# Graph message-passing layer followed by five gated recurrent steps over nodes

A Trainium2 kernel in raw Bass, and a series of changes to it. Each change is traced through the code, then its result is given.

The kernel first normalises 50000 node rows, 49920 of them in 65 blocks, then processes 196 edge tiles in 49 quads of four tiles, and then runs five recurrent steps over nodes and edge slots. `pipeline` gives each engine a list of bodies with lags, so that in step `s` a body works on block or quad `s - lag`; the first and last steps are unrolled and the middle is a loop. The sync engine loads and stores through small rings such as `nring`, the gpsimd engine gathers rows by index, the tensor engine transposes and multiplies into banks of `ps`, and the scalar and vector engines evacuate and normalise. Order between engines comes only from semaphores: `Steps` counts the marks of a body, and every DMA adds 16 to the semaphore given to it. Inside one engine the order of the list is the order of issue, so a wait in one body also holds back every body behind it.

## The inputs

The reference program's inputs, by name, type and shape:

~~~text
x: float32 [50000, 64]
src: int32 [25000]
dst: int32 [25000]
edge_attr_64: float32 [25000, 64]
edge_type_4: int32 [25000]
L0_gnn_W_msg_w: float32 [64, 128]
L0_gnn_W_msg_b: float32 [64]
L0_gnn_W_apply_w: float32 [64, 128]
L0_gnn_W_apply_b: float32 [64]
L1_gnn_W: float32 [4, 64, 64]
L1_gnn_b: float32 [4, 64]
L1_gnn_w_ih: float32 [192, 64]
L1_gnn_w_hh: float32 [192, 64]
L1_gnn_b_ih: float32 [192]
L1_gnn_b_hh: float32 [192]
~~~

## The kernel

This version passes the check below. Parts that the changes do not touch are left out, as marked.

~~~python
import concourse.bass as bass
from concourse import mybir
from contextlib import ExitStack
F32 = mybir.dt.float32
I32 = mybir.dt.int32
BF16 = mybir.dt.bfloat16
U8 = mybir.dt.uint8
ALU = mybir.AluOpType
ACT = mybir.ActivationFunctionType
AX = mybir.AxisListType
P = 128
N = 50000
E = 25000
D = 64
NT = 4
STEPS = 5
EPS = 1e-5
ET = -(-E // P)
Q = 4
NQ = ET // Q
R = 7
NR = NQ // R
BT = N // P
NB = P * BT
TAIL = N - NB
G = 6
NG = BT // G
H = 2 * Q
HL = BT - H * (NQ - 1)
X_RING = 5
ROWS = NB + P * ET
SKIP = 1000000
TAIL_P = E % P
def flat(ap):
    return ap.rearrange("p a b -> p (a b)")
def pipeline(eng, n, lags, back=2, tail=0):
    deep = max(lag for lag, _ in lags)
    for s in range(deep + back):
        for lag, body in lags:
            if s >= lag:
                body(s - lag)
    with eng.Fori(deep + back, n - tail) as s:
        for lag, body in lags:
            body(s - lag)
    for s in range(n - tail, n + deep):
        for lag, body in lags:
            if s - lag < n:
                body(s - lag)
class Steps:
    def __init__(self, sem, per):
        self.sem, self.per = sem, per
    def begin(self, eng, it):
        self.eng, self.it, self.done = eng, it, 0
    def mark(self, ins):
        self.done += 1
        assert self.done <= self.per
        ins.then_inc(self.sem, 1)
    def link(self, ins):
        self.mark(ins)
        self.eng.wait_ge(self.sem, self.per * self.it + self.done)
    def end(self):
        assert self.done == self.per, (self.done, self.per)
    def wait(self, eng, it, k=None):
        if isinstance(it, int) and it < 0:
            return
        eng.wait_ge(self.sem, self.per * it + (self.per if k is None else k))
def program(nc, x, edge_attr, dst_col, dst_next, dst_row, prev_last, src_col, slot_node, type_col,
            wm_t, bm, wa_t, ba, wl_t, bl, wih_t, whh_t, bih, bhh, out):
    ctx = ExitStack()
    with ctx:
        def sb(name, shape, dt=F32):
            return ctx.enter_context(nc.sbuf_tensor(name, shape, dt))
        def sem(name):
            return ctx.enter_context(nc.semaphore(name))
        node_row = nc.dram_tensor("node_row", [N, 1], I32, kind="Internal").ap()
        h0_tab = nc.dram_tensor("h0_tab", [N, D], F32, kind="Internal").ap()
        x1_tab = nc.dram_tensor("x1_tab", [ROWS, D], F32, kind="Internal").ap()
        state = [nc.dram_tensor(f"state{k}", [ROWS, D], F32, kind="Internal").ap() for k in range(STEPS)]
        def node_part(tab):
            return tab[0:NB, :].rearrange("(p t) d -> p (t d)", t=BT)
        def slot_part(tab):
            return tab[NB:ROWS, :].rearrange("(p t) d -> p (t d)", t=ET)
# ... lines 83 to 145 left out
        def carve(at, width):
            return shared[:, at * D:(at + width) * D]
        def tiles(ap, n):
            return ap.rearrange("p (n d) -> p n d", n=n)
# ... lines 150 to 156 left out
        ps = ctx.enter_context(nc.psum_tensor("ps", [P, 8, 512], F32))
# ... lines 158 to 199 left out
        s_held = sem("s_held")
        def hold(eng):
            eng.sem_inc(s_held, 1)
        def gates_a():
            return ps[:, 4:6, :].rearrange("p a (t c) -> p (a t) c", c=4 * D)
        def gates_b():
            return ps[:, 6:8, :].rearrange("p a (t c) -> p (a t) c", c=4 * D)
# ... lines 207 to 209 left out
        def _(sp):
            def load(dst, src):
                consts.append(1)
                sp.dma_start(dst, src).then_inc(s_const, 16)
# ... lines 214 to 246 left out
            W = G * D
            x_v, h0_v = node_part(x), node_part(h0_tab)
            def b0_load(i):
                b0_vc.wait(sp, i - X_RING, 1)
                sp.dma_start(nring[:, bass.ds((i % X_RING) * W, W)], x_v[:, bass.ds(i * W, W)]).then_inc(b0_ld, 16)
            def b0_store_h0(i):
                b0_vb.wait(sp, i)
                sp.dma_start(h0_v[:, bass.ds(i * W, W)], flat(stage[:, :, :])).then_inc(b0_sth, 16)
            def b0_store_x1(i):
                b0_vc.wait(sp, i, 1)
                sp.dma_start(node_part(x1_tab)[:, bass.ds(i * W, W)], flat(x1b[:, :, :])).then_inc(b0_stx, 16)
            def b0_store_state(i):
                b0_vd.wait(sp, i)
                sp.dma_start(node_part(state[0])[:, bass.ds(i * W, W)], flat(hnew[:, 0:G, :])).then_inc(b0_sts, 16)
            def b0_arrived(s, n):
                if not isinstance(n, int) or n > 0:
                    sp.wait_ge(s, 16 * n)
                    hold(sp)
            pipeline(sp, NG, [(0, lambda i: b0_arrived(b0_ld, i)), (0, b0_load),
                              (2, lambda i: b0_arrived(b0_sth, i)), (2, b0_store_h0),
                              (4, lambda i: b0_arrived(b0_stx, i)), (4, b0_store_x1),
                              (5, lambda i: b0_arrived(b0_sts, i)), (5, b0_store_state)], back=7)
            C = R * Q * P
            def rows_in(r):
                if not isinstance(r, int) or r > 0:
                    sp.wait_ge(s_same, 2 * R * Q * r)
                sp.dma_start(drow[:, :], dst_row[:, bass.ds(r * C, C)].to_broadcast([P, C])).then_inc(s_drow, 16)
            rows_in(0)
            with sp.Fori(1, NR) as r:
                rows_in(r)
            V = Q * D
            def a0_load(i):
                a0_he.wait(sp, i - 4)
                sp.dma_start(nring[:, bass.ds((i % 4) * V, V)], edge_attr[:, bass.ds(i * V, V)]).then_inc(a0_ea, 16)
                sp.wait_ge(a0_ea, 16 * (i + 1))
                hold(sp)
            def a0_store_x1(i):
                a0_upd.wait(sp, i, 5)
                sp.dma_start(slot_part(x1_tab)[:, bass.ds(i * V, V)], flat(x1b[:, 0:Q, :])).then_inc(a0_stx, 16)
                sp.wait_ge(a0_stx, 16 * (i + 1))
                hold(sp)
            def a0_store(i):
                a0_vd.wait(sp, i)
                sp.dma_start(slot_part(state[0])[:, bass.ds(i * V, V)], h_slot[:, bass.ds(i * V, V)]).then_inc(a0_sts, 16)
                sp.wait_ge(a0_sts, 16 * (i + 1))
                hold(sp)
            sp.wait_ge(b0_sth, 16 * NG)
            b0_vd.wait(sp, NG - 1)
            pipeline(sp, NQ, [(0, a0_load), (3, a0_store_x1), (5, a0_store)], back=5)
            for k in range(STEPS):
                last = k == STEPS - 1
                src_t = node_part(state[k])
                dst_t = node_part(out if last else state[k + 1])
                if k == 0:
                    a0_he.wait(sp, NQ - 1)
                    sp.wait_ge(b0_sts, 16 * NG)
                    sp.wait_ge(b0_stx, 16 * NG)
                def cols(i):
                    w = (HL if isinstance(i, int) and i == NQ - 1 else H) * D
                    return bass.ds(i * H * D, w), w
                def b_load(i):
                    it = i + k * NQ
                    b_new.wait(sp, it - 4)
                    hold(sp)
                    c, w = cols(i)
                    sp.dma_start(nring[:, bass.ds((it % 4) * H * D, w)], src_t[:, c]).then_inc(b_ld, 16)
                    if last:
                        if not isinstance(i, int) or i >= 4:
                            sp.wait_ge(b_fin, i - 3)
                        sp.dma_start(xring_b[:, bass.ds((it % 4) * H * D, w)], node_part(x1_tab)[:, c]).then_inc(b_ld1, 16)
                        sp.wait_ge(b_ld1, 16 * (i + 1))
                    sp.wait_ge(b_ld, 16 * (it + 1))
                    hold(sp)
                def b_store(i):
                    it = i + k * NQ
                    if last:
                        sp.wait_ge(b_fin, i + 1)
                    else:
                        b_new.wait(sp, it)
                    c, w = cols(i)
                    sp.dma_start(dst_t[:, c], flat((fin if last else hnew)[:, :, :])[:, 0:w]).then_inc(b_st, 16)
                    sp.wait_ge(b_st, 16 * (it + 1))
                    hold(sp)
# ... lines 330 to 337 left out
            def f_load(i):
                if not isinstance(i, int):
                    sp.wait_ge(f_v, i - 3)
                sp.dma_start(nring[:, bass.ds((i % 4) * V, V)], slot_part(x1_tab)[:, bass.ds(i * V, V)]).then_inc(f_ld, 16)
                sp.wait_ge(f_ld, 16 * (i + 1))
                hold(sp)
# ... lines 344 to 347 left out
            for q in range(R):
                sp.wait_ge(f_sc[q], 16 * Q * NR)
        @block.gpsimd
        def _(pool):
            setup = [0]
            def mark(ins):
                setup[0] += 1
                ins.then_inc(s_setup, 1)
                pool.wait_ge(s_setup, setup[0])
# ... lines 357 to 381 left out
            T = R * Q
            pool.wait_ge(s_prep, 9)
            pool.wait_ge(s_minit, 32)
            def step(ins):
                ins.then_inc(s_pool, 1)
            with pool.Fori(0, NR) as r:
                step(pool.tensor_copy(idx_st[:, 0, :], own_idx[:, bass.ds(r * T, T)]))
                step(pool.tensor_copy(val_st[:, :], slot_row[:, bass.ds(r * T, T)]))
                pool.wait_ge(s_pool, 2 * r + 2)
                hold(pool)
                for t in range(T):
                    pool.indirect_dma_start(out=node_row[:, :],
                                            out_offset=bass.IndirectOffsetOnAxis(ap=idx_st[:, 0, t:t + 1], axis=0),
                                            in_=val_st[:, t:t + 1], in_offset=None,
                                            bounds_check=N - 1, oob_is_err=False).then_inc(s_mset, 16)
                pool.wait_ge(s_mset, 16 * T * (r + 1))
                hold(pool)
            with pool.Fori(0, NR) as r:
                step(pool.tensor_copy(idx_st[:, 0, :], src_i[:, bass.ds(r * T, T)]))
                pool.wait_ge(s_pool, 2 * NR + 2 * r + 1)
                hold(pool)
                for t in range(T):
                    pool.indirect_dma_start(out=val_st[:, t:t + 1], out_offset=None, in_=node_row[:, :],
                                            in_offset=bass.IndirectOffsetOnAxis(ap=idx_st[:, 0, t:t + 1], axis=0)
                                            ).then_inc(s_mget, 16)
                pool.wait_ge(s_mget, 16 * T * (r + 1))
                step(pool.tensor_copy(src_row[:, bass.ds(r * T, T)], val_st[:, :]))
                pool.wait_ge(s_pool, 2 * NR + 2 * r + 2)
                hold(pool)
            pool.dma_start(tail_now[TAIL_P:TAIL_P + TAIL, :], node_row[NB:N, :]).then_inc(s_tailnow, 16)
            pool.wait_ge(b0_sth, 16 * NG)
            pool.wait_ge(s_tail, 32)
            pool.wait_ge(s_same, 2 * ET)
            done = 4 * NR
            def a0_quad_in(r, q):
                i = r * R + q
                for j in range(Q):
                    t = q * Q + j
                    pool.indirect_dma_start(out=xring[:, t * D:(t + 1) * D], out_offset=None, in_=x[:, :],
                                            in_offset=bass.IndirectOffsetOnAxis(ap=idx_st[:, 0, t:t + 1], axis=0)
                                            ).then_inc(a0_g[q], 16)
                    pool.indirect_dma_start(out=ring[:, t * D:(t + 1) * D], out_offset=None, in_=h0_tab[:, :],
                                            in_offset=bass.IndirectOffsetOnAxis(ap=idx_st[:, 1, t:t + 1], axis=0)
                                            ).then_inc(a0_g[q], 16)
            def forward(sems, q, r, per, quad_sem):
                pool.wait_ge(sems[q], per * (r + 1))
                pool.sem_inc(quad_sem, 1)
            def a0_round(r):
                step(pool.tensor_copy(idx_st[:, 0, :], slot_i[:, bass.ds(r * T, T)]))
                step(pool.tensor_copy(idx_st[:, 1, :], src_i[:, bass.ds(r * T, T)]))
                pool.wait_ge(s_pool, done + 2 * r + 2)
                hold(pool)
                for q in range(R):
                    if not isinstance(r, int):
                        a0_upd.wait(pool, (r - 1) * R + q)
                        hold(pool)
                    a0_quad_in(r, q)
                    if q:
# ... lines 440 to 489 left out
            for q in range(R):
                pool.wait_ge(f_sc[q], 16 * Q * NR)
        @block.scalar
        def _(act):
            def copy(out_, in_):
                return nc.scalar.activation(out_, in_, ACT.Copy)
            def root(u, n, p=P):
                return nc.scalar.activation(ln_s[0:p, u, 3, 0:n], ln_s[0:p, u, 2, 0:n], ACT.Sqrt,
                                            bias=eps[0:p, :], scale=1.0 / D)
# ... lines 499 to 501 left out
            def square(u, n):
                return nc.scalar.activation(ln_q[:, u, 0:n, :], ln_c[:, u, 0:n, :], ACT.Square)
            def one(steps, it, ins):
                steps.begin(act, it)
                steps.mark(ins())
                steps.end()
            def b0_root1(i):
                b0_vd.wait(act, i, 1)
                one(b0_rt1, i, lambda: root(1, G))
            def b0_root0(i):
                b0_vb.wait(act, i, 1)
                one(b0_rt0, i, lambda: root(0, G))
            def b0_copy(i):
                b0_tr.wait(act, i)
                b0_mm.wait(act, i - 1)
                b0_ev.begin(act, i)
                b0_ev.mark(copy(hT[0:D, 0:3 * P], ps[0:D, 0, 0:3 * P]))
                b0_ev.mark(copy(hT[0:D, 3 * P:6 * P], ps[0:D, 1, 0:3 * P]))
                b0_ev.end()
            def b0_square1(i):
                b0_vc.wait(act, i)
                b0_vd.wait(act, i - 1, 1)
                one(b0_sq1, i, lambda: square(1, G))
            def b0_square0(i):
                b0_va.wait(act, i)
                b0_vb.wait(act, i - 1, 1)
                one(b0_sq0, i, lambda: square(0, G))
# ... lines 529 to 531 left out
            V = Q * D
            def a0_he_in(i):
                a0_he.begin(act, i)
                act.wait_ge(a0_quad, i + 1)
                a0_p0.wait(act, i - 1)
                a0_he.mark(copy(he[:, :, 0:D], tiles(ring[:, bass.ds((i % R) * V, V)], Q)))
                act.wait_ge(a0_ea, 16 * (i + 1))
                a0_he.mark(copy(he[:, :, D:2 * D], tiles(nring[:, bass.ds((i % 4) * V, V)], Q)))
                a0_he.end()
            def a0_copy(i):
                a0_p0.wait(act, i)
                a0_p1.wait(act, i - 1)
                one(a0_ev, i, lambda: copy(heT, ps[:, 0, :]))
            def a0_hi(i):
                a0_msg.wait(act, i, 1)
                a0_p2.wait(act, i - 1, 1)
                a0_cut.begin(act, i)
                a0_cut.mark(copy(parts[:, 0, :, 0:D], m[:, :, :]))
            def a0_mid(i):
                a0_msg.wait(act, i, 2)
                a0_cut.mark(copy(parts[:, 1, :, 0:D], mres[:, :, :]))
                a0_cut.end()
            def a0_root0(i):
                a0_vb.wait(act, i, 1)
                one(a0_rt0, i, lambda: root(0, Q))
            def a0_copy_h(i):
                a0_p2.wait(act, i)
                a0_p3.wait(act, i - 1)
                one(a0_evh, i, lambda: copy(hT[0:D, 0:Q * P], ps[0:D, 1, :]))
            def a0_root1(i):
                a0_vd.wait(act, i, 1)
                one(a0_rt1, i, lambda: root(1, Q))
            def a0_square0(i):
                a0_va.wait(act, i)
                a0_vb.wait(act, i - 1, 1)
                one(a0_sq0, i, lambda: square(0, Q))
            def a0_square1(i):
                a0_upd.wait(act, i)
                a0_vd.wait(act, i - 1, 1)
                one(a0_sq1, i, lambda: square(1, Q))
            pipeline(act, NQ, [(4, a0_root1), (1, a0_root0), (1, a0_hi), (1, a0_mid), (2, a0_copy_h),
                               (0, a0_he_in), (3, a0_square1), (0, a0_copy), (0, a0_square0)])
            a0_vd.wait(act, NQ - 1)
            for k in range(STEPS):
                at = lambda i: i + k * NQ
                def stage_nodes(i):
                    act.wait_ge(b_ld, 16 * (at(i) + 1))
                    b_tr.wait(act, at(i) - 1)
                    one(b_stg, at(i), lambda: copy(flat(stage_b), nring[:, bass.ds((at(i) % 4) * H * D, H * D)]))
                def copy_nodes(u):
                    def body(i):
                        b_tr.wait(act, at(i), u + 1)
                        b_gate.wait(act, at(i) - 1, u + 1)
                        if u == 0:
                            b_ev.begin(act, at(i))
                        b_ev.mark(copy(hT_b[0:D, u * Q * P:(u + 1) * Q * P], ps[0:D, 0, :]))
                    return body
                def sigmoid_nodes(u):
                    def body(i):
                        b_gate.wait(act, at(i), u + 1)
                        if u == 0:
                            b_sig.begin(act, at(i))
                            b_new.wait(act, at(i) - 1)
                        b_sig.mark(nc.scalar.activation(rz_b[:, u * Q:(u + 1) * Q, :], gates_b()[:, :, 0:2 * D], ACT.Sigmoid))
                    return body
                def tanh_nodes(i):
                    b_pre.wait(act, at(i))
                    b_new.wait(act, at(i) - 1)
                    one(b_tanh, at(i), lambda: nc.scalar.activation(flat(cn_b), flat(pre_b), ACT.Tanh))
                def stage_src(i):
                    act.wait_ge(a_quad, at(i) + 1)
                    a_tr.wait(act, at(i) - 1)
                    one(a_stg, at(i), lambda: copy(flat(stage[:, 0:Q, :]), ring[:, bass.ds((i % R) * V, V)]))
                def copy_src(i):
                    a_tr.wait(act, at(i))
                    a_mm.wait(act, at(i) - 1)
                    one(a_ev, at(i), lambda: copy(hT[0:D, 0:Q * P], ps[0:D, 0, :]))
                def type0(i):
                    a_mm.wait(act, at(i))
                    a_res.wait(act, at(i) - 1)
                    one(a_m0, at(i), lambda: copy(m[:, :, :], psf[:, 512:1536].rearrange("p (a t d) -> p a t d", t=NT, d=D)[:, :, 0, :]))
                def hi(i):
                    a_msg.wait(act, at(i))
                    a_agg.wait(act, at(i) - 1)
                    a_cut.begin(act, at(i))
                    a_cut.mark(copy(parts[:, 0, :, 0:D], m[:, :, :]))
                def mid(i):
                    a_res.wait(act, at(i), 1)
                    a_cut.mark(copy(parts[:, 1, :, 0:D], mres[:, :, :]))
                    a_cut.end()
                def stage_slots(i):
                    a_trh.wait(act, at(i) - 1)
                    one(a_stgh, at(i), lambda: copy(flat(stage2[:, :, :]), h_slot[:, bass.ds(i * V, V)]))
                def copy_slots(i):
                    a_trh.wait(act, at(i))
                    a_gate.wait(act, at(i) - 1)
                    one(a_evh, at(i), lambda: copy(stack[D:2 * D, :], ps[0:D, 0, :]))
                def sigmoid_slots(i):
                    a_gate.wait(act, at(i))
                    a_new.wait(act, at(i) - 1)
                    one(a_sig, at(i), lambda: nc.scalar.activation(rz[:, :, :], gates_a()[:, :, 0:2 * D], ACT.Sigmoid))
                def tanh_slots(i):
                    a_pre.wait(act, at(i))
                    one(a_tanh, at(i), lambda: nc.scalar.activation(flat(cn[:, :, :]), flat(pre[:, :, :]), ACT.Tanh))
                pipeline(act, NQ, [(2, hi), (2, stage_slots), (2, tanh_nodes), (2, mid), (3, sigmoid_slots),
                                   (2, copy_slots), (3, tanh_slots), (0, stage_nodes), (1, sigmoid_nodes(0)),
                                   (0, copy_nodes(0)), (0, stage_src), (1, type0), (0, copy_src),
                                   (1, sigmoid_nodes(1)), (0, copy_nodes(1))])
        @block.vector
        def _(dve):
            count = [0]
            def link(ins):
                count[0] += 1
                ins.then_inc(s_prep, 1)
                dve.wait_ge(s_prep, count[0])
            def ln_head(st, u, src, n, p=P):
                wide = lambda a: a.rearrange("p (n o) -> p n o", o=1).to_broadcast([p, n, D])
                st(nc.vector.tensor_reduce(ln_s[0:p, u, 0, 0:n], src, axis=AX.X, op=ALU.add))
                st(nc.vector.tensor_scalar(ln_s[0:p, u, 1, 0:n], ln_s[0:p, u, 0, 0:n], -1.0 / D, None, ALU.mult))
                st(nc.vector.tensor_tensor(ln_c[0:p, u, 0:n, :], src, wide(ln_s[0:p, u, 1, 0:n]), ALU.add))
                st(nc.vector.tensor_tensor(ln_q[0:p, u, 0:n, :], ln_c[0:p, u, 0:n, :], ln_c[0:p, u, 0:n, :], ALU.mult))
            def ln_sum(u, n, p=P):
                return nc.vector.tensor_reduce(ln_s[0:p, u, 2, 0:n], ln_q[0:p, u, 0:n, :], axis=AX.X, op=ALU.add)
            def ln_inv(u, n, p=P):
                return nc.vector.reciprocal(ln_s[0:p, u, 4, 0:n], ln_s[0:p, u, 3, 0:n])
            def ln_out(u, dst, n, p=P):
                wide = ln_s[0:p, u, 4, 0:n].rearrange("p (n o) -> p n o", o=1).to_broadcast([p, n, D])
                return nc.vector.scalar_tensor_tensor(dst, ln_c[0:p, u, 0:n, :], 0.0, wide, ALU.max, ALU.mult)
            dve.wait_ge(s_tail, 16)
            ln_head(link, 0, x1b[0:TAIL, 0:1, :], 1, TAIL)
# ... lines 662 to 683 left out
            W = G * D
            def ln_centre(st, u, src, n):
                wide = ln_s[:, u, 1, 0:n].rearrange("p (n o) -> p n o", o=1).to_broadcast([P, n, D])
                st.link(nc.vector.tensor_reduce(ln_s[:, u, 0, 0:n], src, axis=AX.X, op=ALU.add))
                st.link(nc.vector.tensor_scalar(ln_s[:, u, 1, 0:n], ln_s[:, u, 0, 0:n], -1.0 / D, None, ALU.mult))
                st.mark(nc.vector.tensor_tensor(ln_c[:, u, 0:n, :], src, wide, ALU.add))
            def xs(i):
                return tiles(nring[:, bass.ds((i % X_RING) * W, W)], G)
            def stored(s, i):
                if not isinstance(i, int) or i > 0:
                    dve.wait_ge(s, 16 * i)
            def b0_sum1(i):
                b0_vd.begin(dve, i)
                b0_sq1.wait(dve, i)
                b0_vd.mark(ln_sum(1, G))
            def b0_sum0(i):
                b0_vb.begin(dve, i)
                b0_sq0.wait(dve, i)
                b0_vb.mark(ln_sum(0, G))
            def b0_x1(i):
                b0_vc.begin(dve, i)
                b0_mm.wait(dve, i)
                stored(b0_stx, i)
                b0_vc.link(nc.vector.scalar_tensor_tensor(x1b, tiles(ps[:, 2, 0:W], G), 0.0, xs(i), ALU.max, ALU.add))
            def b0_out1(i):
                b0_rt1.wait(dve, i)
                b0_vd.link(ln_inv(1, G))
                stored(b0_sts, i)
                b0_vd.mark(ln_out(1, hnew[:, 0:G, :], G))
                b0_vd.end()
            def b0_out0(i):
                b0_rt0.wait(dve, i)
                b0_vb.link(ln_inv(0, G))
                b0_tr.wait(dve, i - 1)
                stored(b0_sth, i)
                b0_vb.mark(ln_out(0, stage[:, :, :], G))
                b0_vb.end()
            def b0_centre1(i):
                b0_vd.wait(dve, i - 1)
                b0_sq1.wait(dve, i - 1)
                ln_centre(b0_vc, 1, x1b, G)
                b0_vc.end()
            def b0_centre0(i):
                b0_va.begin(dve, i)
                dve.wait_ge(b0_ld, 16 * (i + 1))
                b0_vb.wait(dve, i - 1)
                ln_centre(b0_va, 0, xs(i), G)
                b0_va.end()
            pipeline(dve, NG, [(4, b0_sum1), (1, b0_sum0), (3, b0_x1), (4, b0_out1), (1, b0_out0),
                               (3, b0_centre1), (0, b0_centre0)])
            T = R * Q
            with dve.Fori(0, NR) as r:
                dve.wait_ge(s_drow, 16 * (r + 1))
                hold(dve)
                with dve.Fori(0, T) as t:
                    g = r * T + t
                    nc.vector.tensor_scalar(same[:, bass.ds(g * P, P)], drow[:, bass.ds(t * P, P)],
                                            dst_f[:, bass.ds(g, 1)], None, ALU.is_equal).then_inc(s_same, 1)
                    nc.vector.tensor_scalar(cont[:, bass.ds(g * P, P)], drow[0:D + 1, bass.ds(t * P, P)],
                                            prev_f[:, bass.ds(g, 1)], None, ALU.is_equal).then_inc(s_same, 1)
            dve.wait_ge(s_same, 2 * ET)
            V = Q * D
            dve.wait_ge(b0_stx, 16 * NG)
            dve.wait_ge(b0_sts, 16 * NG)
            link(nc.vector.memset(aggT, 0.0))
            link(nc.vector.memset(stack[:, :], 0.0))
            def xq(i):
                return tiles(xring[:, bass.ds((i % R) * V, V)], Q)
            def a0_sum1(i):
                a0_vd.begin(dve, i)
                a0_sq1.wait(dve, i)
                a0_vd.mark(ln_sum(1, Q))
            def a0_sum0(i):
                a0_vb.begin(dve, i)
                a0_sq0.wait(dve, i)
                a0_vb.mark(ln_sum(0, Q))
            def a0_m(i):
                a0_msg.begin(dve, i)
                a0_p1.wait(dve, i)
                a0_cut.wait(dve, i - 1)
                bias = bm_all[:, :].rearrange("p (o d) -> p o d", o=1).to_broadcast([P, Q, D])
                a0_msg.link(nc.vector.tensor_tensor(m[:, :, :], tiles(ps[:, 2, 0:V], Q), bias, ALU.add))
            def a0_out1(i):
                a0_rt1.wait(dve, i)
                a0_vd.link(ln_inv(1, Q))
                a0_vd.mark(ln_out(1, tiles(h_slot[:, bass.ds(i * V, V)], Q), Q))
                a0_vd.end()
            def a0_rest(i):
                a0_cut.wait(dve, i, 1)
                a0_msg.link(nc.vector.tensor_tensor(mres[:, :, :], m[:, :, :], parts[:, 0, :, 0:D], ALU.subtract))
            def a0_out0(i):
                a0_rt0.wait(dve, i)
                a0_vb.link(ln_inv(0, Q))
                a0_p2.wait(dve, i - 1)
                a0_vb.mark(ln_out(0, stage[:, 0:Q, :], Q))
                a0_vb.end()
            def a0_low(i):
                a0_cut.wait(dve, i, 2)
                a0_msg.mark(nc.vector.tensor_tensor(parts[:, 2, :, 0:D], mres[:, :, :], parts[:, 1, :, 0:D], ALU.subtract))
                a0_msg.end()
            def a0_update(i):
                a0_upd.begin(dve, i)
                a0_p3.wait(dve, i)
# ... lines 787 to 789 left out
                wide = rdeg[:, 1, :].rearrange("p (n o) -> p n o", o=1).to_broadcast([P, Q, D])
                a0_upd.link(nc.vector.tensor_tensor(fin[:, 0:Q, :], agg[:, :, 0:D], wide, ALU.mult))
                a0_upd.link(nc.vector.tensor_tensor(fin[:, 0:Q, :], tiles(ps[:, 6, 0:V], Q), fin[:, 0:Q, :], ALU.add))
                stored(a0_stx, i)
# ... lines 794 to 796 left out
                a0_upd.end()
            def a0_sums(i):
                a0_sum.begin(dve, i)
                a0_p2.wait(dve, i, 1)
                a0_p3.wait(dve, i - 1)
                for j in range(Q):
                    before = (j + Q - 1) % Q * P + P - 1
                    c = slice(j * P, (j + 1) * P)
                    a0_sum.link(nc.vector.scalar_tensor_tensor(
                        aggT[0:D + 1, c], cont[:, bass.ds((i * Q + j) * P, P)], aggT[0:D + 1, before:before + 1],
                        ps[0:D + 1, 4, c], ALU.mult, ALU.add))
                a0_sum.end()
            def a0_centre0(i):
                a0_va.begin(dve, i)
                dve.wait_ge(a0_quad, i + 1)
                a0_vb.wait(dve, i - 1)
                ln_centre(a0_va, 0, xq(i), Q)
                a0_va.end()
            pipeline(dve, NQ, [(1, a0_m), (4, a0_sum1), (1, a0_sum0), (1, a0_rest), (4, a0_out1), (1, a0_low),
                               (1, a0_out0), (3, a0_update), (2, a0_sums), (0, a0_centre0)])
            dve.wait_ge(s_tailnow, 16)
            link(nc.vector.tensor_tensor(tail_f[:, 0:1], tail_now[:, :], slot_row[:, ET - 1:ET], ALU.is_equal))
            link(nc.vector.tensor_scalar(tail_f[:, 1:2], cand[:, :], -float(SKIP), None, ALU.add))
            link(nc.vector.tensor_tensor(tail_f[:, 2:3], tail_f[:, 0:1], tail_f[:, 1:2], ALU.mult))
            link(nc.vector.tensor_scalar(tail_f[:, 3:4], tail_f[:, 2:3], float(SKIP), None, ALU.add))
            link(nc.vector.tensor_tensor(own_idx[:, ET - 1:ET], own_idx[:, ET - 1:ET], tail_f[:, 3:4], ALU.min))
            link(nc.vector.memset(hT_b[D:2 * D, :], 0.0))
            nc.vector.memset(hT_b[D:D + 1, :], 1.0).then_inc(s_ones, 1)
            for k in range(STEPS):
                last = k == STEPS - 1
                at = lambda i: i + k * NQ
                if k:
                    a_gate.wait(dve, k * NQ - 1)
                link(nc.vector.memset(stack[0:D, Q * P - 1:Q * P], 0.0))
                def rest(i):
                    a_res.begin(dve, at(i))
                    a_cut.wait(dve, at(i), 1)
                    a_res.link(nc.vector.tensor_tensor(mres[:, :, :], m[:, :, :], parts[:, 0, :, 0:D], ALU.subtract))
                def low(i):
                    a_cut.wait(dve, at(i), 2)
                    a_res.mark(nc.vector.tensor_tensor(parts[:, 2, :, 0:D], mres[:, :, :], parts[:, 1, :, 0:D], ALU.subtract))
                    a_res.end()
                def blend_nodes(i):
                    b_new.begin(dve, at(i))
                    h = tiles(nring[:, bass.ds((at(i) % 4) * H * D, H * D)], H)
                    b_tanh.wait(dve, at(i))
                    b_new.link(nc.vector.tensor_tensor(blend_b[:, :, :], h, cn_b, ALU.subtract))
                    b_new.link(nc.vector.tensor_tensor(blend_b[:, :, :], blend_b[:, :, :], rz_b[:, :, D:2 * D], ALU.mult))
                    stored(b_st, at(i))
                    b_new.mark(nc.vector.tensor_tensor(hnew[:, :, :], blend_b[:, :, :], cn_b, ALU.add))
                    b_new.end()
                    if last:
                        b_new.wait(dve, at(i))
                        dve.wait_ge(b_ld1, 16 * (i + 1))
                        x1 = tiles(xring_b[:, bass.ds((at(i) % 4) * H * D, H * D)], H)
                        nc.vector.tensor_tensor(fin[:, :, :], hnew[:, :, :], x1, ALU.add).then_inc(b_fin, 1)
                def pre_slots(i):
                    a_pre.begin(dve, at(i))
                    a_sig.wait(dve, at(i))
                    a_pre.link(nc.vector.tensor_tensor(pre[:, :, :], gates_a()[:, :, 2 * D:3 * D], rz[:, :, 0:D], ALU.mult))
                    a_pre.mark(nc.vector.tensor_tensor(pre[:, :, :], gates_a()[:, :, 3 * D:4 * D], pre[:, :, :], ALU.add))
                    a_pre.end()
                def run_sums(i):
                    a_sum.begin(dve, at(i))
                    a_agg.wait(dve, at(i))
                    a_gate.wait(dve, at(i) - 1)
                    for j in range(Q):
                        before = (j + Q - 1) % Q * P + P - 1
                        c = slice(j * P, (j + 1) * P)
                        a_sum.link(nc.vector.scalar_tensor_tensor(
                            stack[0:D, c], cont[0:D, bass.ds((i * Q + j) * P, P)], stack[0:D, before:before + 1],
                            ps[0:D, 3, c], ALU.mult, ALU.add))
                    a_sum.end()
# ... lines 870 to 877 left out
                def pre_nodes(u):
                    def body(i):
                        if u == 0:
                            b_pre.begin(dve, at(i))
                        half = slice(u * Q, (u + 1) * Q)
                        b_sig.wait(dve, at(i), u + 1)
                        b_tanh.wait(dve, at(i) - 1)
                        b_pre.link(nc.vector.tensor_tensor(pre_b[:, half, :], gates_b()[:, :, 2 * D:3 * D],
                                                           rz_b[:, half, 0:D], ALU.mult))
                        b_pre.mark(nc.vector.tensor_tensor(pre_b[:, half, :], pre_b[:, half, :],
                                                           bin_all[:, :].rearrange("p (o d) -> p o d", o=1).to_broadcast([P, Q, D]), ALU.add))
                    return body
                def by_type(i):
                    a_msg.begin(dve, at(i))
                    a_msg.link(nc.vector.tensor_copy(tm_st[:, :, :], tmask[:, :, bass.ds(i * Q, Q)]))
                    a_m0.wait(dve, at(i))
                    all_t = psf[:, 512:1536].rearrange("p (a t d) -> p a t d", t=NT, d=D)
                    for t in range(1, NT):
                        hold(dve)
                        mask = tm_st[:, t - 1, :].rearrange("p (n o) -> p n o", o=1).to_broadcast([P, Q, D])
                        a_msg.link(nc.vector.copy_predicated(m[:, :, :], mask, all_t[:, :, t, :]))
                    a_msg.end()
                pipeline(dve, NQ, [(2, rest), (2, blend_nodes), (2, low), (3, pre_slots), (2, run_sums),
                                   (3, blend_slots), (1, pre_nodes(0)), (1, by_type), (1, pre_nodes(1))])
            def f_add(i, ring_free):
                dve.wait_ge(f_ld, 16 * (i + 1))
                slot = (i % R) * V
                nc.vector.tensor_tensor(ring[:, bass.ds(slot, V)], h_slot[:, bass.ds(i * V, V)],
                                        nring[:, bass.ds((i % 4) * V, V)], ALU.add).then_inc(f_v, 1)
            a_new.wait(dve, NQ * STEPS - 1)
            a_stg.wait(dve, NQ * STEPS - 1)
            for q in range(R):
                f_add(q, None)
            with dve.Fori(1, NR) as r:
                for q in range(R):
                    dve.wait_ge(f_sc[q], 16 * Q * r)
                    f_add(r * R + q, None)
        @block.tensor
        def _(pe):
# ... lines 917 to 919 left out
            def transposes(src, n, bank):
                hold(pe)
                for j in range(n):
                    b, c = (bank + j // 3, j % 3) if n == G else (bank, j)
                    last = nc.tensor.transpose(ps[0:D, b, c * P:(c + 1) * P], src[:, j, :], ident[:, :])
                return last
            def b0_transpose(i):
                b0_vb.wait(pe, i)
                b0_ev.wait(pe, i - 1)
                b0_tr.begin(pe, i)
                b0_tr.mark(transposes(stage, G, 0))
            def b0_own(i):
                b0_ev.wait(pe, i)
                b0_vc.wait(pe, i - 1, 1)
                for j in range(G):
                    last = nc.tensor.matmul(ps[:, 2, j * D:(j + 1) * D], hT[:, j * P:(j + 1) * P], wa1[:, :], start=True, stop=True)
                b0_mm.begin(pe, i)
                b0_mm.mark(last)
            pipeline(pe, NG, [(3, b0_own), (2, b0_transpose)])
            def a0_0(i):
                a0_p0.begin(pe, i)
                a0_he.wait(pe, i)
                a0_ev.wait(pe, i - 1)
                for j in range(Q):
                    last = nc.tensor.transpose(ps[:, 0, j * P:(j + 1) * P], he[:, j, :], ident[:, :])
                a0_p0.mark(last)
            def a0_1(i):
                a0_p1.begin(pe, i)
                a0_ev.wait(pe, i)
# ... lines 949 to 951 left out
                a0_p1.mark(last)
            def sums(i, wide, bank):
                for j in range(Q):
                    for part in range(3):
                        last = nc.tensor.matmul(ps[0:wide, bank, j * P:(j + 1) * P], parts[:, part, j, 0:wide],
                                                same[:, bass.ds((i * Q + j) * P, P)], start=part == 0, stop=part == 2)
                return last
            def a0_2(i):
                a0_p2.begin(pe, i)
                a0_msg.wait(pe, i)
# ... lines 962 to 964 left out
                a0_evh.wait(pe, i - 1)
                a0_p2.mark(transposes(stage, Q, 1))
            def a0_3(i):
                a0_p3.begin(pe, i)
                a0_sum.wait(pe, i)
                a0_evh.wait(pe, i)
                a0_upd.wait(pe, i - 1, 4)
                for j in range(Q):
                    nc.tensor.matmul(ps[:, 5, j * (D + 1):(j + 1) * (D + 1)], aggT[:, j * P:(j + 1) * P], wa2[:, :], start=True, stop=True)
                for j in range(Q):
                    last = nc.tensor.matmul(ps[:, 6, j * D:(j + 1) * D], hT[:, j * P:(j + 1) * P], wa1[:, :], start=True, stop=True)
                a0_p3.mark(last)
            pe.wait_ge(s_same, 2 * ET)
            pipeline(pe, NQ, [(3, a0_3), (2, a0_2), (1, a0_1), (0, a0_0)])
            a0_vd.wait(pe, NQ - 1)
            pe.wait_ge(s_ones, 1)
            for k in range(STEPS):
                at = lambda i: i + k * NQ
                def one(steps, it, last):
                    steps.begin(pe, it)
                    steps.mark(last)
                def transpose_slots(i):
                    a_stgh.wait(pe, at(i))
                    if isinstance(i, int) and i == NQ - 1:
                        a_evh.wait(pe, at(i) - 1)
                    else:
                        b_ev.wait(pe, at(i) + 1)
                    one(a_trh, at(i), transposes(stage2, Q, 0))
                def transpose_nodes(u):
                    def body(i):
                        if u == 0:
                            b_stg.wait(pe, at(i))
                            a_evh.wait(pe, at(i) - 2)
                            if isinstance(i, int) and i == 1:
                                b_ev.wait(pe, at(0))
                            b_tr.begin(pe, at(i))
                        else:
                            a_ev.wait(pe, at(i))
                        b_tr.mark(transposes(stage_b[:, u * Q:(u + 1) * Q, :], Q, 0))
                    return body
                def transpose_src(i):
                    a_stg.wait(pe, at(i))
                    b_ev.wait(pe, at(i), 1)
                    one(a_tr, at(i), transposes(stage, Q, 0))
# ... lines 1009 to 1015 left out
                def tile_sums(i):
                    a_res.wait(pe, at(i))
                    a_sum.wait(pe, at(i) - 1)
                    one(a_agg, at(i), sums(i, D, 3))
# ... lines 1020 to 1044 left out
def kernel(x, src, dst, edge_attr_64, edge_type_4, L0_gnn_W_msg_w, L0_gnn_W_msg_b, L0_gnn_W_apply_w,
# ... lines 1046 to 1051 left out
    def columns(v, pad):
        v = np.concatenate([np.asarray(v), np.asarray(pad, np.int32)])
        return np.ascontiguousarray(v.reshape(ET, P).T)
# ... lines 1055 to 1080 left out
    args = [nc.dram_tensor(f"in_{name}", a.shape, mybir.dt.from_np(a.dtype), kind="ExternalInput").ap()
            for name, a in arrays.items()]
    out = nc.dram_tensor("out", [N, D], F32, kind="ExternalOutput").ap()
# ... lines 1084 to 1087 left out
~~~

## The check

Each version is built for the chip and then run in the instruction-level simulator with its race detector on. The run must end, and the outputs must be finite and agree with the reference within bounds. A version can fail by a data race (a PSUM bank conflict among them), a semaphore race, a deadlock, NaN or inf, wrong values, a read of memory that it has not written, or a refusal by the build. The simulator fills memory that was never written with NaN and refuses most reads of bytes that still belong to an earlier tile.

## Change 1, to the kernel above

~~~diff
--- before.py
+++ after.py
@@ -276,10 +276,9 @@
                 rows_in(r)
             V = Q * D
             def a0_load(i):
+                b0_arrived(a0_ea, i)
                 a0_he.wait(sp, i - 4)
                 sp.dma_start(nring[:, bass.ds((i % 4) * V, V)], edge_attr[:, bass.ds(i * V, V)]).then_inc(a0_ea, 16)
-                sp.wait_ge(a0_ea, 16 * (i + 1))
-                hold(sp)
             def a0_store_x1(i):
                 a0_upd.wait(sp, i, 5)
                 sp.dma_start(slot_part(x1_tab)[:, bass.ds(i * V, V)], flat(x1b[:, 0:Q, :])).then_inc(a0_stx, 16)
@@ -292,7 +291,7 @@
                 hold(sp)
             sp.wait_ge(b0_sth, 16 * NG)
             b0_vd.wait(sp, NG - 1)
-            pipeline(sp, NQ, [(0, a0_load), (3, a0_store_x1), (5, a0_store)], back=5)
+            pipeline(sp, NQ, [(0, a0_load), (4, a0_store_x1), (5, a0_store)], back=5)
             for k in range(STEPS):
                 last = k == STEPS - 1
                 src_t = node_part(state[k])
~~~

The change makes `a0_load` wait on `a0_ea` for the previous load before issuing its own instead of waiting for its own arrival afterwards, and moves `a0_store_x1` from lag 3 to lag 4. Two things are to be checked: whether each `a0_ea` count that `a0_he_in` waits for proves that its own slot of `nring` has landed, and whether the `a0_stx` wait in `a0_update` can always be met.

`b0_arrived(a0_ea, i)` puts `sp.wait_ge(s, 16 * n)` in front of every load but the first. When load `i` is issued, loads 0 to `i - 1` have given all their increments and the count is exactly 16 * i. Load `i + 1` waits for 16 * (i + 1), so only load `i` can bring the count there. The Trainium skill ("DMA: Bandwidth & Descriptors") states that the full 16 means all data landed. The count in `a0_he_in` therefore proves slot `i % 4`, and load `i + 4` rewrites that slot only after `a0_he.wait(sp, i - 4)`.

`stored(a0_stx, i)` in update `i` asks for stores 0 to `i - 1`. At lag 4, store `i - 1` stands in sync step `i + 3`, behind load `i + 3`, which needs `a0_he` of quad `i - 1`. That `a0_he_in` stands in scalar step `i - 1`; the newest update awaited ahead of it is `i - 5`, in `a0_square1`, and its gather asks for update `i - 8`. Store `i - 1` needs update `i - 1`. Nothing here asks for update `i`, so the wait is met.

Verdict: it passes the check.

Result: the version passed the check.

## Change 2, to the kernel above

~~~diff
--- before.py
+++ after.py
@@ -813,7 +813,7 @@
                 ln_centre(a0_va, 0, xq(i), Q)
                 a0_va.end()
             pipeline(dve, NQ, [(1, a0_m), (4, a0_sum1), (1, a0_sum0), (1, a0_rest), (4, a0_out1), (1, a0_low),
-                               (1, a0_out0), (3, a0_update), (2, a0_sums), (0, a0_centre0)])
+                               (1, a0_out0), (0, a0_centre0), (3, a0_update), (2, a0_sums)])
             dve.wait_ge(s_tailnow, 16)
             link(nc.vector.tensor_tensor(tail_f[:, 0:1], tail_now[:, :], slot_row[:, ET - 1:ET], ALU.is_equal))
             link(nc.vector.tensor_scalar(tail_f[:, 1:2], cand[:, :], -float(SKIP), None, ALU.add))
~~~

The change moves `a0_centre0` ahead of `a0_update` and `a0_sums` in the vector engine's edge pipeline, with all lags kept. Two things are to be checked: whether the `a0_quad` count awaited by `a0_centre0` can be reached without an `a0_upd` count from the `a0_update` now behind it, and whether `ln_s` and `ln_c` slot 0 are free when `a0_centre0` writes them.

In vector step `s`, `a0_centre0` works on quad `s` and the `a0_update` now behind it on quad `s - 3`. Updates through `s - 4` were issued in earlier steps. The gather of quad `s` = 7r + q follows `a0_upd.wait(pool, (r - 1) * R + q)`, which is update `s - 7`, three quads older than the newest one already passed. `a0_sums` of quad `s - 2` feeds `a0_3` and then update `s - 2`, which that gather does not ask for either. So `dve.wait_ge(a0_quad, i + 1)` depends on nothing behind it.

Slot 0 of `ln_c` and `ln_s` was last used for quad `s - 1`. `a0_sum0` waited for `a0_sq0`, so the scalar square has read `ln_c`. `a0_out0` waited for `a0_rt0`, so the root has read `ln_s`. The three marks of `a0_vb` end with `ln_out`, the last reader, and `a0_out0` still stands ahead in the same step. `a0_vb.wait(dve, i - 1)` asks for all three marks before `ln_centre` writes, so the slot is free.

Verdict: it passes the check.

Result: the version passed the check.

## Change 3, to the kernel above

~~~diff
--- before.py
+++ after.py
@@ -27,6 +27,7 @@
 NG = BT // G
 H = 2 * Q
 HL = BT - H * (NQ - 1)
+CH = 2 * R
 X_RING = 5
 ROWS = NB + P * ET
 SKIP = 1000000
@@ -266,20 +267,23 @@
                               (2, lambda i: b0_arrived(b0_sth, i)), (2, b0_store_h0),
                               (4, lambda i: b0_arrived(b0_stx, i)), (4, b0_store_x1),
                               (5, lambda i: b0_arrived(b0_sts, i)), (5, b0_store_state)], back=7)
-            C = R * Q * P
+            C = CH * P
             def rows_in(r):
-                if not isinstance(r, int) or r > 0:
-                    sp.wait_ge(s_same, 2 * R * Q * r)
-                sp.dma_start(drow[:, :], dst_row[:, bass.ds(r * C, C)].to_broadcast([P, C])).then_inc(s_drow, 16)
-            rows_in(0)
-            with sp.Fori(1, NR) as r:
+                if not isinstance(r, int) or r > 1:
+                    sp.wait_ge(s_same, 2 * r - 2)
+                sp.dma_start(drow[:, bass.ds((r % 2) * C, C)], dst_row[:, bass.ds(r * C, C)].to_broadcast([P, C])
+                             ).then_inc(s_drow, 16)
+                sp.wait_ge(s_drow, 16 * (r + 1))
+                hold(sp)
+            for r in range(2):
+                rows_in(r)
+            with sp.Fori(2, ET // CH) as r:
                 rows_in(r)
             V = Q * D
             def a0_load(i):
+                b0_arrived(a0_ea, i)
                 a0_he.wait(sp, i - 4)
                 sp.dma_start(nring[:, bass.ds((i % 4) * V, V)], edge_attr[:, bass.ds(i * V, V)]).then_inc(a0_ea, 16)
-                sp.wait_ge(a0_ea, 16 * (i + 1))
-                hold(sp)
             def a0_store_x1(i):
                 a0_upd.wait(sp, i, 5)
                 sp.dma_start(slot_part(x1_tab)[:, bass.ds(i * V, V)], flat(x1b[:, 0:Q, :])).then_inc(a0_stx, 16)
@@ -411,7 +415,7 @@
             pool.dma_start(tail_now[TAIL_P:TAIL_P + TAIL, :], node_row[NB:N, :]).then_inc(s_tailnow, 16)
             pool.wait_ge(b0_sth, 16 * NG)
             pool.wait_ge(s_tail, 32)
-            pool.wait_ge(s_same, 2 * ET)
+            pool.wait_ge(s_same, 2 * ET // CH)
             done = 4 * NR
             def a0_quad_in(r, q):
                 i = r * R + q
@@ -633,7 +637,7 @@
                 def tanh_slots(i):
                     a_pre.wait(act, at(i))
                     one(a_tanh, at(i), lambda: nc.scalar.activation(flat(cn[:, :, :]), flat(pre[:, :, :]), ACT.Tanh))
-                pipeline(act, NQ, [(2, hi), (2, stage_slots), (2, tanh_nodes), (2, mid), (3, sigmoid_slots),
+                pipeline(act, NQ, [(2, hi), (2, tanh_nodes), (2, mid), (2, stage_slots), (3, sigmoid_slots),
                                    (2, copy_slots), (3, tanh_slots), (0, stage_nodes), (1, sigmoid_nodes(0)),
                                    (0, copy_nodes(0)), (0, stage_src), (1, type0), (0, copy_src),
                                    (1, sigmoid_nodes(1)), (0, copy_nodes(1))])
@@ -731,17 +735,16 @@
                 b0_va.end()
             pipeline(dve, NG, [(4, b0_sum1), (1, b0_sum0), (3, b0_x1), (4, b0_out1), (1, b0_out0),
                                (3, b0_centre1), (0, b0_centre0)])
-            T = R * Q
-            with dve.Fori(0, NR) as r:
+            with dve.Fori(0, ET // CH) as r:
                 dve.wait_ge(s_drow, 16 * (r + 1))
-                hold(dve)
-                with dve.Fori(0, T) as t:
-                    g = r * T + t
-                    nc.vector.tensor_scalar(same[:, bass.ds(g * P, P)], drow[:, bass.ds(t * P, P)],
-                                            dst_f[:, bass.ds(g, 1)], None, ALU.is_equal).then_inc(s_same, 1)
-                    nc.vector.tensor_scalar(cont[:, bass.ds(g * P, P)], drow[0:D + 1, bass.ds(t * P, P)],
-                                            prev_f[:, bass.ds(g, 1)], None, ALU.is_equal).then_inc(s_same, 1)
-            dve.wait_ge(s_same, 2 * ET)
+                rows = drow[:, bass.ds((r % 2) * CH * P, CH * P)].rearrange("p (t e) -> p t e", e=P)
+                def wide(v, p):
+                    return v[:, bass.ds(r * CH, CH)].rearrange("p (t o) -> p t o", o=1).to_broadcast([p, CH, P])
+                def tile_block(v):
+                    return v[:, bass.ds(r * CH * P, CH * P)].rearrange("p (t e) -> p t e", e=P)
+                nc.vector.tensor_tensor(tile_block(same), rows, wide(dst_f, P), ALU.is_equal).then_inc(s_same, 1)
+                nc.vector.tensor_tensor(tile_block(cont), rows[0:D + 1], wide(prev_f, D + 1), ALU.is_equal).then_inc(s_same, 1)
+            dve.wait_ge(s_same, 2 * ET // CH)
             V = Q * D
             dve.wait_ge(b0_stx, 16 * NG)
             dve.wait_ge(b0_sts, 16 * NG)
@@ -840,7 +843,9 @@
                     b_new.begin(dve, at(i))
                     h = tiles(nring[:, bass.ds((at(i) % 4) * H * D, H * D)], H)
                     b_tanh.wait(dve, at(i))
-                    b_new.link(nc.vector.tensor_tensor(blend_b[:, :, :], h, cn_b, ALU.subtract))
+                    b_new.mark(nc.vector.tensor_tensor(blend_b[:, :, :], h, cn_b, ALU.subtract))
+                def blend_nodes2(i):
+                    b_new.wait(dve, at(i), 1)
                     b_new.link(nc.vector.tensor_tensor(blend_b[:, :, :], blend_b[:, :, :], rz_b[:, :, D:2 * D], ALU.mult))
                     stored(b_st, at(i))
                     b_new.mark(nc.vector.tensor_tensor(hnew[:, :, :], blend_b[:, :, :], cn_b, ALU.add))
@@ -897,7 +902,7 @@
                         mask = tm_st[:, t - 1, :].rearrange("p (n o) -> p n o", o=1).to_broadcast([P, Q, D])
                         a_msg.link(nc.vector.copy_predicated(m[:, :, :], mask, all_t[:, :, t, :]))
                     a_msg.end()
-                pipeline(dve, NQ, [(2, rest), (2, blend_nodes), (2, low), (3, pre_slots), (2, run_sums),
+                pipeline(dve, NQ, [(2, rest), (2, blend_nodes), (2, low), (2, blend_nodes2), (3, pre_slots), (2, run_sums),
                                    (3, blend_slots), (1, pre_nodes(0)), (1, by_type), (1, pre_nodes(1))])
             def f_add(i, ring_free):
                 dve.wait_ge(f_ld, 16 * (i + 1))
@@ -974,7 +979,7 @@
                 for j in range(Q):
                     last = nc.tensor.matmul(ps[:, 6, j * D:(j + 1) * D], hT[:, j * P:(j + 1) * P], wa1[:, :], start=True, stop=True)
                 a0_p3.mark(last)
-            pe.wait_ge(s_same, 2 * ET)
+            pe.wait_ge(s_same, 2 * ET // CH)
             pipeline(pe, NQ, [(3, a0_3), (2, a0_2), (1, a0_1), (0, a0_0)])
             a0_vd.wait(pe, NQ - 1)
             pe.wait_ge(s_ones, 1)
~~~

The change builds `same` and `cont` in blocks of `CH` tiles from a two-slot `drow`, defers the `a0_ea` wait, moves `stage_slots` after `mid`, and splits `blend_nodes` in two. Two things are to be checked: whether the `s_same` count in `rows_in` proves that both readers of a `drow` half have finished, and whether `b_new` counts still order `blend_b` across `blend_nodes` and `blend_nodes2`.

`CH` is 14, so a block is 1792 columns and two blocks fill the 3584 columns of `drow`. Block `r` reuses the half of block `r - 2`. Each block makes two marks on `s_same`, one per `tensor_tensor`, so blocks 0 to `r - 2` make 2 * (r - 1) marks, exactly the awaited `2 * r - 2`. The Trainium skill ("PSUM — Partial Sum Buffer") calls the VectorE queue strict FIFO, so a later block cannot supply them. Fourteen blocks give 28 marks, and `2 * ET // CH` is 28 at all three final waits. Each load waits for its own `s_drow` count, so one is in flight.

`b_new` still gets three marks. `blend_nodes2` waits for the first before the multiply, and `link` waits for the second before the add. The next subtract waits for `b_tanh`, and `tanh_nodes` waits for all three of the previous quad.

`mid` waits only for `rest`, ahead of `blend_nodes`, and `tanh_nodes` only for marks of the vector step before, so moving `stage_slots` behind both closes no circle. Each `a0_load` waits for 16 * i, so one load is in flight on `a0_ea`.

Verdict: it passes the check.

Result: the version passed the check.

## Change 4, on top of change 3

~~~diff
--- before.py
+++ after.py
@@ -281,9 +281,10 @@
                 rows_in(r)
             V = Q * D
             def a0_load(i):
-                b0_arrived(a0_ea, i)
                 a0_he.wait(sp, i - 4)
                 sp.dma_start(nring[:, bass.ds((i % 4) * V, V)], edge_attr[:, bass.ds(i * V, V)]).then_inc(a0_ea, 16)
+                sp.wait_ge(a0_ea, 16 * (i + 1))
+                hold(sp)
             def a0_store_x1(i):
                 a0_upd.wait(sp, i, 5)
                 sp.dma_start(slot_part(x1_tab)[:, bass.ds(i * V, V)], flat(x1b[:, 0:Q, :])).then_inc(a0_stx, 16)
@@ -573,8 +574,8 @@
                 a0_upd.wait(act, i)
                 a0_vd.wait(act, i - 1, 1)
                 one(a0_sq1, i, lambda: square(1, Q))
-            pipeline(act, NQ, [(4, a0_root1), (1, a0_root0), (1, a0_hi), (1, a0_mid), (2, a0_copy_h),
-                               (0, a0_he_in), (3, a0_square1), (0, a0_copy), (0, a0_square0)])
+            pipeline(act, NQ, [(0, a0_he_in), (1, a0_hi), (4, a0_root1), (1, a0_root0), (1, a0_mid), (0, a0_square0),
+                               (0, a0_copy), (2, a0_copy_h), (3, a0_square1)])
             a0_vd.wait(act, NQ - 1)
             for k in range(STEPS):
                 at = lambda i: i + k * NQ
@@ -816,7 +817,7 @@
                 ln_centre(a0_va, 0, xq(i), Q)
                 a0_va.end()
             pipeline(dve, NQ, [(1, a0_m), (4, a0_sum1), (1, a0_sum0), (1, a0_rest), (4, a0_out1), (1, a0_low),
-                               (1, a0_out0), (3, a0_update), (2, a0_sums), (0, a0_centre0)])
+                               (1, a0_out0), (0, a0_centre0), (3, a0_update), (2, a0_sums)])
             dve.wait_ge(s_tailnow, 16)
             link(nc.vector.tensor_tensor(tail_f[:, 0:1], tail_now[:, :], slot_row[:, ET - 1:ET], ALU.is_equal))
             link(nc.vector.tensor_scalar(tail_f[:, 1:2], cand[:, :], -float(SKIP), None, ALU.add))
@@ -980,7 +981,7 @@
                     last = nc.tensor.matmul(ps[:, 6, j * D:(j + 1) * D], hT[:, j * P:(j + 1) * P], wa1[:, :], start=True, stop=True)
                 a0_p3.mark(last)
             pe.wait_ge(s_same, 2 * ET // CH)
-            pipeline(pe, NQ, [(3, a0_3), (2, a0_2), (1, a0_1), (0, a0_0)])
+            pipeline(pe, NQ, [(1, a0_1), (3, a0_3), (0, a0_0), (2, a0_2)])
             a0_vd.wait(pe, NQ - 1)
             pe.wait_ge(s_ones, 1)
             for k in range(STEPS):
~~~

The change restores the wait for each load's own arrival in `a0_load` and reorders the bodies of the edge pipelines on the scalar, vector and tensor engines, keeping their lags. Two things are to be checked: whether the waits among `a0_he_in`, `a0_0`, `a0_2` and `a0_hi` form no cycle, and whether `a0_centre0` can obtain its `a0_quad` count before `a0_update` and `a0_sums` run.

In step `s` the scalar queue leads with `a0_he_in` of quad `s`. Besides its gather and its load, it waits for `a0_p0` of quad `s - 1`. The load stands behind `a0_store_x1` of quad `s - 4`, whose update belongs to vector step `s - 1`. On the tensor engine `a0_1` waits for `a0_ev` of `s - 1`, and `a0_3` for sums, copies and updates of step `s - 1`. `a0_0` then takes `a0_he` of quad `s`, and the printed waits of `a0_2` ask for `a0_msg` of `s - 2` and `a0_evh` of `s - 3`, both from step `s - 1`. `a0_hi` of `s - 1` needs `a0_m`, fed by `a0_1`, and the first mark of `a0_2`. The chain runs one way: `a0_he_in`, `a0_0`, `a0_2`, `a0_hi`.

`a0_centre0` of quad `s` needs a gather that waits for update `s - 7`, while updates through `s - 4` were already passed. The vector bodies ahead of it need `a0_hi`, `a0_root1`, `a0_root0` and `a0_mid`, all ahead of `a0_square0`, which waits for `a0_va`. No circle closes.

Verdict: it passes the check.

Result: the version passed the check.

## Change 5, on top of change 3

~~~diff
--- before.py
+++ after.py
@@ -281,10 +281,11 @@
                 rows_in(r)
             V = Q * D
             def a0_load(i):
-                b0_arrived(a0_ea, i)
                 a0_he.wait(sp, i - 4)
                 sp.dma_start(nring[:, bass.ds((i % 4) * V, V)], edge_attr[:, bass.ds(i * V, V)]).then_inc(a0_ea, 16)
             def a0_store_x1(i):
+                sp.wait_ge(a0_ea, 16 * (i + 5)) if not isinstance(i, int) or i + 5 <= NQ else None
+                hold(sp)
                 a0_upd.wait(sp, i, 5)
                 sp.dma_start(slot_part(x1_tab)[:, bass.ds(i * V, V)], flat(x1b[:, 0:Q, :])).then_inc(a0_stx, 16)
                 sp.wait_ge(a0_stx, 16 * (i + 1))
@@ -296,7 +297,7 @@
                 hold(sp)
             sp.wait_ge(b0_sth, 16 * NG)
             b0_vd.wait(sp, NG - 1)
-            pipeline(sp, NQ, [(0, a0_load), (3, a0_store_x1), (5, a0_store)], back=5)
+            pipeline(sp, NQ, [(0, a0_load), (4, a0_store_x1), (5, a0_store)], back=5)
             for k in range(STEPS):
                 last = k == STEPS - 1
                 src_t = node_part(state[k])
~~~

The change removes the `a0_ea` wait from `a0_load`, places a wait for 16 * (i + 5) with a `hold` in `a0_store_x1`, and moves that body from lag 3 to lag 4. Two things are to be checked: whether every `a0_ea` count awaited by `a0_he_in` identifies one landed load during the first steps, and whether the new wait never asks for a load not yet issued.

In sync steps 0 to 3 only `a0_load` runs, since both stores have lags of 4 and 5. `a0_he.wait(sp, i - 4)` returns at once for a negative step, so loads 0, 1, 2 and 3 are issued with no wait between them, and all four add 16 to `a0_ea`. Load 4 waits for `a0_he` of quad 0, so four loads can be in flight while `a0_he_in(0)` waits for 16 of a possible 64.

Sixteen increments need not be those of load 0. Fifteen engines may finish load 0, and one of them load 1, while the sixteenth still writes load 0. The Trainium skill ("DMA: Bandwidth & Descriptors") describes this case: a later DMA's engine completions fill the count when two in flight share a semaphore. The scalar copy would then read stale partitions of slot 0 in `nring`, on a chip too.

The new wait is reachable: in step `s` it asks for 16 * (s + 1) just after load `s`, and it is skipped once `i + 5` exceeds 49. It first acts in step 4, too late for `a0_he_in(0)`, whose wait is a semaphore race.

Verdict: it fails with a semaphore race.

Result: the version failed with a semaphore race.

~~~text
SemaphoreRace: Activation (I-4124) waits for semaphore $128 a0_ea >= 16, which can be met by SP (I-379) (incremented it to 16) and also by SP (I-382) (incremented it to 64): on hardware the wait may pass after either.
~~~

## Change 6, on top of change 3

~~~diff
--- before.py
+++ after.py
@@ -281,9 +281,10 @@
                 rows_in(r)
             V = Q * D
             def a0_load(i):
-                b0_arrived(a0_ea, i)
                 a0_he.wait(sp, i - 4)
                 sp.dma_start(nring[:, bass.ds((i % 4) * V, V)], edge_attr[:, bass.ds(i * V, V)]).then_inc(a0_ea, 16)
+                sp.wait_ge(a0_ea, 16 * (i + 1))
+                hold(sp)
             def a0_store_x1(i):
                 a0_upd.wait(sp, i, 5)
                 sp.dma_start(slot_part(x1_tab)[:, bass.ds(i * V, V)], flat(x1b[:, 0:Q, :])).then_inc(a0_stx, 16)
@@ -296,7 +297,7 @@
                 hold(sp)
             sp.wait_ge(b0_sth, 16 * NG)
             b0_vd.wait(sp, NG - 1)
-            pipeline(sp, NQ, [(0, a0_load), (3, a0_store_x1), (5, a0_store)], back=5)
+            pipeline(sp, NQ, [(0, a0_load), (4, a0_store_x1), (5, a0_store)], back=5)
             for k in range(STEPS):
                 last = k == STEPS - 1
                 src_t = node_part(state[k])
~~~

The change makes `a0_load` wait for its own arrival on `a0_ea` again, followed by `hold`, and moves `a0_store_x1` from lag 3 to lag 4. Two things are to be checked: whether the `a0_stx` count awaited by `a0_update` comes from a store that the sync engine can reach by then, and whether `x1b` stays unchanged until `a0_store_x1` has read it.

Update `i` waits through `stored(a0_stx, i)` for 16 * i, which stores 0 to `i - 1` supply. Store `i - 1` now stands in sync step `i + 3`, behind load `i + 3`. That load needs `a0_he` of quad `i - 1` and then its own 16 increments, which depend on no compute engine. `a0_he_in` of quad `i - 1` is in scalar step `i - 1`, where the newest update awaited ahead of it is `i - 5`, in `a0_square1`. Store `i - 1` itself asks for count 5 of update `i - 1`, and `a0_store` in the sync step before asks for `a0_vd` of quad `i - 3`. All belong to vector steps before `i + 3`, where update `i` stands, so the sync engine reaches the store.

`a0_store_x1` reads `x1b` after count 5 of its update, and waits for its own 16 * (i + 1) before another store is issued, so one store is in flight. The next update asks for that same 16 * (i + 1); its printed operations ahead of the wait write `fin`, not `x1b`. A later store thus delays the next update and does not lose its data.

Verdict: it passes the check.

Result: the version passed the check.
